# A change to a kernel

A Trainium2 kernel in raw Bass. Each change is traced through the code before it is run; then its result is given, and at the end why.

## The inputs

From the reference program:

~~~python
kernel_name = 'mk_vit_tower_postln_d4_tok_img768_r4_2fa9ba'
~~~

The reference program's inputs, by name, type and shape:

~~~text
x: float32 [64, 3, 96, 96]
L0_tok_W_proj: float32 [192, 768]
L0_tok_b_proj: float32 [192]
L0_attn_W_up: float32 [192, 576]
L0_attn_conv_w: float32 [288, 1, 4]
L0_attn_conv_b: float32 [288]
L0_attn_Wq: float32 [288, 288]
L0_attn_Wk: float32 [288, 288]
L0_attn_Wv: float32 [288, 288]
L0_attn_Wi: float32 [864, 8]
L0_attn_bi: float32 [8]
L0_attn_Wf: float32 [864, 8]
L0_attn_bf: float32 [8]
L0_attn_norm_w: float32 [288]
L0_attn_skip: float32 []
L0_attn_W_down: float32 [288, 192]
L0_ffn_w_in: float32 [1024, 192]
L0_ffn_g_in: float32 [192]
L0_ffn_w_out: float32 [192, 512]
L0_ffn_g_out: float32 [512]
L1_attn_w_qkv: float32 [576, 192]
L1_attn_b_qkv: float32 [576]
L1_attn_w_proj: float32 [192, 192]
L1_attn_b_proj: float32 [192]
L1_attn_projection: float32 [64, 16]
L1_ffn_ln1_g: float32 [192]
L1_ffn_ln1_b: float32 [192]
L1_ffn_qkv_w: float32 [192, 576]
L1_ffn_qkv_b: float32 [576]
L1_ffn_proj_w: float32 [192, 192]
L1_ffn_proj_b: float32 [192]
L1_ffn_ln2_g: float32 [192]
L1_ffn_ln2_b: float32 [192]
L1_ffn_gate_w: float32 [192, 8]
L1_ffn_w1: float32 [8, 192, 768]
L1_ffn_b1: float32 [8, 768]
L1_ffn_w2: float32 [8, 768, 192]
L1_ffn_b2: float32 [8, 192]
L2_attn_W_mem: float32 [192, 204]
L2_attn_conv_k: float32 [4, 1, 204]
L2_attn_W_q: float32 [192, 768]
L2_attn_theta_d_raw: float32 [1, 1, 12, 16, 4]
L2_attn_decay_slopes: float32 [12]
L2_attn_score_scale: float32 [12]
L2_attn_tanh_scale: float32 [12]
L2_attn_W_re: float32 [12, 16, 96]
L2_attn_W_im: float32 [12, 16, 96]
L2_attn_norm_scale: float32 [1, 1, 12, 16]
L2_attn_gate_W: float32 [192, 12]
L2_attn_gate_b: float32 [12]
L2_attn_skip_down_W: float32 [192, 48]
L2_attn_skip_up_W: float32 [48, 1152]
L2_attn_highway_scale: float32 [1, 1, 12, 1]
L2_attn_out_W: float32 [576, 192]
L2_ffn_gate_w: float32 [16, 192]
L2_ffn_shared_wg: float32 [2, 192, 768]
L2_ffn_shared_wu: float32 [2, 192, 768]
L2_ffn_shared_wd: float32 [2, 768, 192]
L2_ffn_wg: float32 [16, 192, 768]
L2_ffn_wu: float32 [16, 192, 768]
L2_ffn_wd: float32 [16, 768, 192]
L3_attn_w_in: float32 [576, 192]
L3_attn_w_out: float32 [192, 192]
L3_ffn_router_w: float32 [192, 8]
L3_ffn_wi: float32 [8, 192, 768]
L3_ffn_wo: float32 [8, 768, 192]
~~~

## The kernel

This version passes the check below. Parts that the changes do not touch are left out, as marked.

~~~python
from contextlib import ExitStack
import concourse.bass as bass
from concourse import mybir
F32 = mybir.dt.float32
BF16 = mybir.dt.bfloat16
ALU = mybir.AluOpType
ACT = mybir.ActivationFunctionType
AX = mybir.AxisListType.X
AXY = mybir.AxisListType.XY
D = 192
CH = 96
IMG = 36
T = 3 * IMG
NT = 22
G = 2
NP = NT // G
C = G * T
# ... lines 18 to 20 left out
BLOCK = 128
# ... lines 22 to 24 left out
class Lane:
# ... lines 26 to 31 left out
    def then(self, ins, sem=None):
        if sem is None:
# ... lines 34 to 43 left out
class Stage:
    def __init__(self, nc, name, cst):
        self.nc, self.name, self.ctx = nc, name, ExitStack()
        self.psum, self.bank, self.cst = cst.get("psum"), 0, cst
        self.own, self.before = [], cst.get("semaphores", [])
# ... lines 49 to 54 left out
    def sb(self, name, shape, dt=F32):
        return self.ctx.enter_context(self.nc.sbuf_tensor(f"{self.name}_{name}", shape, dt))
    def ps(self, shape):
        size = 1
        for n in shape[1:]:
            size *= n
        banks = self.psum[:, self.bank:self.bank + size // 512, :].rearrange("p a n -> p (a n)")
        self.bank += size // 512
        assert self.bank <= 8
        if len(shape) == 3:
            return banks.rearrange("p (a b) -> p a b", b=shape[2])
        return banks.rearrange("p (a b c) -> p a b c", b=shape[2], c=shape[3])
# ... lines 67 to 85 left out
        self.nc, self.ctx, self.cst = nc, ExitStack(), cst
        self.A, self.plans = A, plans
# ... lines 88 to 98 left out
    def sb(self, name, shape, dt=F32):
        return self.ctx.enter_context(self.nc.sbuf_tensor(f"ahead_{self.key}_{name}", shape, dt))
def bcast(ap, n):
    return bass.AP(tensor=ap.tensor, offset=ap.offset, ap=[[0, n]] + list(ap.ap))
def credit(eng, *sems):
    for s in sems:
        eng.sem_inc(s, 1)
def fetch(pool, h, hx, it, done, fetched):
    pool.wait_ge(done, it + 1)
    pool.tensor_copy(hx[:], h[:, bass.ds(it * G, G), :]).then_inc(fetched, 1)
def turn_pair(pe, out, hx, ident):
    for c in range(2):
        for u in range(G):
            last = pe.transpose(out[0:CH, c, u * T:(u + 1) * T], hx[:, u, c * CH:(c + 1) * CH], ident[0:T, 0:T])
    return last
# ... lines 114 to 119 stand in the diff
    then(dve.tensor_tensor(tmp, tmp, v, ALU.mult))
    then(dve.tensor_scalar(tmp, tmp, -0.5, 1.5, ALU.mult, ALU.add))
    then(dve.tensor_tensor(r, r, tmp, ALU.mult))
class Norm:
    def __init__(self, S, h, hx):
        self.h, self.hx, self.count = h, hx, NP + 1
        self.st = S.sb("nst", [T, NT, 6])
# ... lines 127 to 129 left out
    def add(self, L, y, x=None):
        dve = L.eng
        L.then(dve.tensor_tensor(self.h[:, bass.ds(L.it * G, G), :], (x or self.hx)[:], y, ALU.add))
        L.end()
        for u in range(G):
            t = bass.ds(L.it * G + u, 1)
            ins = dve.bn_stats(self.st[:, t, :].rearrange("p a n -> p (a n)"), self.h[:, t, :].rearrange("p a n -> p (a n)"))
        ins.then_inc(self.done, 1)
    def finish_vector(self, dve, eps=LN_EPS):
        dve.wait_ge(self.done, self.count)
        for t in range(NT):
            ins = dve.bn_aggr(self.mv[:, t, :], self.st[:, t, :])
# ... lines 142 to 153 left out
class TileLane(Lane):
    def __init__(self, eng, chain, it, u):
        self.eng, self.chain, self.n, self.it, self.u = eng, chain, 0, it, u
        self.now, self.last = eng.snap(it * G + u + 1), None
    def settle(self):
        if self.last:
            self.eng.wait_ge(*self.last)
            self.last = None
def step(lanes, make, sem=None, need=()):
    for L in lanes:
        L.need(*need)
        L.settle()
        ins = make(L.u)
        if sem is None:
# ... lines 168 to 170 left out
        else:
            ins.then_inc(sem, 1)
            L.last = (sem, L.now)
class TileNorm(Norm):
# ... lines 175 to 177 left out
    def add(self, L, y, x=None):
# ... lines 179 to 183 left out
        dve.bn_stats(self.st[:, t, :].rearrange("p a n -> p (a n)"), ht).then_inc(self.done, 1)
def fetch_tile(pool, h, hx, it, u, done, fetched):
    pool.wait_ge(done, it * G + u + 1)
    pool.tensor_copy(hx[:, u, :], h[:, bass.ds(it * G + u, 1), :].rearrange("p a n -> p (a n)")).then_inc(fetched, 1)
def fetch_tiles(pool, h, hx, read, fetched):
    for u in range(G):
        pool.tensor_copy(hx[:, u, :], h[:, u, :]).then_inc(fetched, 1)
    with pool.Fori(1, NP) as it:
        for u in range(G):
            for r in read:
                pool.wait_ge(r, it * G + (u + 1 - G))
            pool.tensor_copy(hx[:, u, :], h[:, bass.ds(it * G + u, 1), :].rearrange("p a n -> p (a n)")).then_inc(fetched, 1)
# ... lines 196 to 205 left out
        py = S.ps([128, 4, 512])
        s_w, s_x0, s_x1, s_y, s_h = S.sems("w", "x0", "x1", "y", "h")
# ... lines 208 to 236 left out
def weights_mlstm(S, A):
    NH, DH, INNER, MC = 8, 36, 288, 3
# ... lines 239 to 276 left out
def stage_mlstm(nc, A, h, cst):
    NH, DH, INNER, MC = 8, 36, 288, 3
    QS = DH ** -0.5
    ident, cmask = cst["ident"], cst["cmask"]
    with Stage(nc, "ml", cst) as S:
        (wup, wq, wk, wv, wqT, wkT, wvT, wgq, wgk, wgv, wd, cw, cb, nw, skip, bif, first0, firstneg, negsel) = cst["ahead"]["ml"]
        wg = S.sb("wg", [CH, 2, MC, 64])
        maskb = S.sb("maskb", [T, 4, T], BF16)
        identb = S.sb("identb", [T, T], BF16)
        hx = S.sb("hx", [T, G, D])
        hT = S.sb("hT", [CH, G, 2, T])
# ... lines 288 to 304 left out
        P0, P1, P2, P3 = [S.ps([128, G, 512]) for i in range(4)]
# ... lines 306 to 311 left out
        with nc.Block() as block:
# ... lines 313 to 415 left out
            def _(act):
                with act.Fori(0, NP) as it:
                    lanes = [TileLane(act, s_act[u], it, u) for u in range(G)]
                    for u, L in enumerate(lanes):
                        L.need(p_hT)
                        act.copy(hT[:, u], cut(P0, u, 2, T)).then_inc(c_hT, 1)
                    for u, L in enumerate(lanes):
                        L.need(p_xz)
                        act.copy(xm[:, u], cut(P1, u, MC, T)).then_inc(c_xm, 1)
                    for u, L in enumerate(lanes):
                        act.activation(sz[:, u], cut(P2, u, MC, T), ACT.Silu).then_inc(c_sz, 1)
                    for u, L in enumerate(lanes):
                        L.need(c_conv)
                        act.activation(xs[:, u], xc[:, u], ACT.Silu).then_inc(c_xs, 1)
# ... lines 430 to 435 left out
                    for u, L in enumerate(lanes):
                        L.need(p_qk)
                        act.copy(qT[:, u], cut(P0, u, 4, T, 128)).then_inc(c_q, 1)
# ... lines 439 to 457 left out
            def _(dve):
# ... lines 459 to 462 left out
                dve.tensor_copy(identb[:], ident[0:T, 0:T]).then_inc(s_m, 1)
                dve.wait_ge(p_wg, 1)
                dve.tensor_copy(wg[:].rearrange("p a m n -> p (a m n)"), P0[0:CH, 0, 0:2 * MC * 64]).then_inc(s_m, 1)
# ... lines 466 to 540 left out
def stage_bitffn(nc, A, h, cst):
    FF = 512
    BF = mybir.dt.bfloat16
    with Stage(nc, "bf", cst) as S:
        w1 = S.sb("w1", [CH, 2, 2 * FF])
# ... lines 546 to 554 left out
        hx = S.sb("hx", [T, G, D])
        xn = S.sb("xn", [T, G, D])
        xb = S.sb("xb", [T, G, D], BF)
        xT = S.sb("xT", [CH, G, 2, T], BF)
# ... lines 559 to 562 left out
        sg = S.sb("sg", [T, G, FF])
        sc = S.sb("sc", [T, 10, G])
        norm = TileNorm(S, h, hx)
        P0, P1, P2, P3 = [S.ps([128, 2, 512]) for i in range(4)]
# ... lines 567 to 570 left out
        with nc.Block() as block:
# ... lines 572 to 587 left out
            def _(pe):
# ... lines 589 to 591 left out
                pe.matmul(P0[:, 1, 0:1], ones[:], wsum[:, 1:2], start=True, stop=True).then_inc(w_sum, 1)
# ... lines 593 to 620 left out
            def _(act):
                with act.Fori(0, NP) as it:
                    lanes = [TileLane(act, None, it, u) for u in range(G)]
                    for u, L in enumerate(lanes):
                        L.need(s_hx)
                        act.activation(xn[:, u, :], hx[:, u, :], ACT.Square, accum_out=sc[:, 0, u:u + 1]).then_inc(q1_sum, 1)
# ... lines 627 to 629 left out
                    for u, L in enumerate(lanes):
                        L.need(p_xT)
                        act.copy(xT[:, u], P3[0:CH, u, 0:2 * T].rearrange("p (c n) -> p c n", c=2)).then_inc(c_xT, 1)
                    for u, L in enumerate(lanes):
                        L.need(p_h)
                        act.activation(sg[:, u, :], [P0, P1][u][0:T, 1, :], ACT.Silu, scale=sc[:, 2, u:u + 1]).then_inc(c_sg, 1)
# ... lines 636 to 654 left out
                then(dve.tensor_copy(idb[:], cst["ident"][0:T, 0:T]))
# ... lines 656 to 714 left out
def stage_performer(nc, A, h, cst):
    NH, DH, M, QG = 12, 16, 64, 4
    ident, same = cst["ident"], cst["same"]
    with Stage(nc, "pf", cst) as S:
        (wqk, bqk, wv, bv, wo, bo, proj) = cst["ahead"]["pf"]
        hx = S.sb("hx", [T, G, D])
        hb = S.sb("hb", [T, G, D])
        hT = S.sb("hT", [CH, G, 2, T])
# ... lines 723 to 728 left out
        on = S.sb("on", [T, G, D])
        oT = S.sb("oT", [CH, G, 2, T])
        norm = TileNorm(S, h, hx)
        P0, P1, P2, P3 = [S.ps([128, G, 512]) for i in range(4)]
# ... lines 733 to 743 left out
        with nc.Block() as block:
# ... lines 745 to 754 left out
            def _(pe):
# ... lines 756 to 770 left out
                with pe.Fori(0, NP) as it:
                    lanes = [TileLane(pe, None, it, u) for u in range(G)]
                    for u, L in enumerate(lanes):
                        L.need(s_hx)
                        turn_tile(pe, P3, hx, u, ident).then_inc(p_hT, 1)
# ... lines 776 to 802 left out
                    for u, L in enumerate(lanes):
                        L.need(c_on)
                        turn_tile(pe, P3, on, u, ident).then_inc(p_oT, 1)
# ... lines 806 to 811 left out
            def _(act):
                act.wait_ge(s_w, 1)
                with act.Fori(0, NP) as it:
                    lanes = [TileLane(act, s_act[u], it, u) for u in range(G)]
                    for u, L in enumerate(lanes):
                        L.need(p_hT)
                        act.copy(hT[:, u], cut(P3, u, 2, CH)).then_inc(c_hT, 1)
# ... lines 819 to 837 left out
            def _(dve):
# ... lines 839 to 841 left out
                with dve.Fori(0, NP) as it:
# ... lines 843 to 860 left out
                    for g in range(NG):
                        for u in range(G):
# ... lines 863 to 865 left out
                            dve.tensor_tensor(aa[:, u, g % 2], cut([P0, P1][g % 2], u, 3), same[:, 0:3, :], ALU.mult).then_inc(c_a, 1)
# ... lines 867 to 879 left out
        self.st = S.sb(name + "_st", [T, NT, 6])
# ... lines 881 to 883 left out
        ins = dve.bn_stats(self.st[:, t, :], self.src[:, t, :])
# ... lines 885 to 927 left out
def stage_attention(nc, A, h, cst):
    NH, DH = 12, 16
    ident, smask, side = cst["ident"], cst["smask"], cst["side"]
    NG = 4
    with Stage(nc, "at", cst) as S:
        (wqk, bqk, wv, bv, wo, bo, lg, lb) = cst["ahead"]["at"]
        mv = S.sb("mv", [T, NT, 2])
        hx = S.sb("hx", [T, G, D])
        hb = S.sb("hb", [T, G, D])
        xn = S.sb("xn", [T, G, D])
        hT = S.sb("hT", [CH, G, 2, T])
# ... lines 939 to 945 left out
        on = S.sb("on", [T, G, D])
        oT = S.sb("oT", [CH, G, 2, T])
        before = Moments(S, "before", h, mv)
        after = Moments(S, "after", side, cst["mv"])
        P0, P1, P2, P3 = [S.ps([128, G, 512]) for i in range(4)]
# ... lines 951 to 960 left out
        with nc.Block() as block:
# ... lines 962 to 973 left out
            def _(pe):
# ... lines 975 to 995 left out
                with pe.Fori(0, NP) as it:
                    lanes = [TileLane(pe, None, it, u) for u in range(G)]
                    for u, L in enumerate(lanes):
                        L.need(c_xn)
                        turn_tile(pe, P3, xn, u, ident).then_inc(p_hT, 1)
# ... lines 1001 to 1020 left out
                    for u, L in enumerate(lanes):
                        L.need(c_on)
                        turn_tile(pe, P3, on, u, ident).then_inc(p_oT, 1)
# ... lines 1024 to 1029 left out
            def _(act):
                act.wait_ge(s_w, 1)
                before.scalar(act)
                with act.Fori(0, NP) as it:
                    lanes = [TileLane(act, None, it, u) for u in range(G)]
                    for u, L in enumerate(lanes):
                        L.need(p_hT)
                        act.copy(hT[:, u], cut(P3, u, 2, CH)).then_inc(c_hT, 1)
# ... lines 1038 to 1043 left out
                    for g in range(NG + 1):
# ... lines 1045 to 1054 left out
                        for u in range(G):
                            if g:
# ... lines 1057 to 1059 left out
                                act.copy(pT[:, u], cut(P1, u, 3)).then_inc(c_t, 1)
# ... lines 1061 to 1065 left out
            def _(dve):
                dve.wait_ge(s_w, 1)
                before.vector(dve)
                with dve.Fori(0, NP) as it:
                    lanes = [TileLane(dve, s_dve[u], it, u) for u in range(G)]
                    for u, L in enumerate(lanes):
                        L.need(s_hx)
                        normed_tile(L, xn, hx, mv, lg, lb, c_xn)
                        dve.tensor_tensor(hb[:, u], hx[:, u], bo[:], ALU.add)
                    for u, L in enumerate(lanes):
                        L.need(p_qkv)
                        for m in range(3):
                            ins = dve.tensor_scalar(qk[:, u, m, :], cut(P0, u, 3, 128)[:, m, :], bqk[:, m:m + 1], None, ALU.add)
# ... lines 1079 to 1097 left out
                    for u, L in enumerate(lanes):
                        L.need(p_y)
                        dve.tensor_tensor(side[:, bass.ds(it * G + u, 1), :].rearrange("p a n -> p (a n)"), hb[:, u],
                                          P0[0:T, u, 0:D], ALU.add).then_inc(s_done, 1)
                dve.wait_ge(s_done, NT + 2)
                after.vector(dve)
def make_route(kind):
    E, TOP = {"gelu": (8, 2), "swiglu": (16, 2), "relu": (8, 1)}[kind]
    def stage_route(nc, A, h, cst):
# ... lines 1107 to 1116 stand in the diff
            sc = S.sb("sc", [T, 4, NT])
            ga = S.sb("ga", [T, NT, E])
            gb = S.sb("gb", [T, NT, E])
            if gelu:
                xn = S.sb("xn", [T, G, D])
                lg = S.sb("lg", [T, D])
                lb = S.sb("lb", [T, D])
                b2 = S.sb("b2", [8, D])
                gT = S.sb("gT", [8, 2, 4 * T])
            else:
                xn = hx
            P0, P1, P2, P3 = [S.ps([128, 2, 512]) for i in range(4)]
# ... lines 1129 to 1135 stand in the diff
            groups = [range(t, min(t + 4, NT)) for t in range(0, NT, 4)]
            def tile(x, it, u):
                return x[:, bass.ds(it * G + u, 1), :].rearrange("p a n -> p (a n)")
            with nc.Block() as block:
                @block.sync
                def _(sp):
                    S.clear_before(sp)
                    load(sp, s_w, loads)
# ... lines 1144 to 1146 left out
                def _(pool):
                    credit(pool, s_done)
                    credit(pool, s_done)
                    with pool.Fori(0, NP) as it:
                        for u in range(G):
                            fetch_tile(pool, side if gelu else h, hx, it, u, s_done, s_hx)
                @block.tensor
                def _(pe):
                    pe.wait_ge(s_w, 16 * len(loads))
                    with pe.Fori(0, NP) as it:
# ... lines 1157 to 1168 stand in the diff
                            if g >= 2:
                                pe.wait_ge(c_b, g - 1)
                            for i, t in enumerate(tiles):
                                ins = pe.transpose(P0[0:8, g % 2, i * T:(i + 1) * T], ga[:, t, :], ident[0:T, 0:T])
                            ins.then_inc(p_g, 1)
# ... lines 1174 to 1180 left out
                def _(act):
                    if kind == "swiglu":
                        with act.Fori(0, NP) as it:
                            for u in range(G):
                                act.wait_ge(c_T, it * G + u + 1)
                                act.copy(xT[:, :, bass.ds((it * G + u) * T, T)], hT[:, u]).then_inc(c_xT, 1)
                    act.wait_ge(c_d, 1)
                    if gelu:
                        act.activation(sc[:, 1, :], sc[:, 0, :], ACT.Exp).then_inc(c_e, 1)
                        for g, tiles in enumerate(groups):
# ... lines 1191 to 1193 left out
                            act.copy(gT[:, g % 2, 0:len(tiles) * T], P0[0:8, g % 2, 0:len(tiles) * T]).then_inc(c_gT, 1)
# ... lines 1195 to 1197 left out
                def _(dve):
                    dve.wait_ge(s_w, 16 * len(loads))
                    with dve.Fori(0, NP) as it:
                        lanes = [TileLane(dve, s_dve[u], it, u) for u in range(G)]
                        if gelu:
                            for u, L in enumerate(lanes):
                                L.need(s_hx)
                                normed_tile(L, xn, hx, mv, lg, lb, c_xn)
                                dve.tensor_copy(tile(side, it, u), xn[:, u])
                                L.end()
# ... lines 1208 to 1214 stand in the diff
                                L.need(c_xT)
                            dve.tensor_copy(tile(lo, it, u), P1[0:T, u, 0:E]).then_inc(s_done, 1)
                    dve.wait_ge(s_done, NT + 2)
                    K = Chain(dve, v)
                    def wide(x):
# ... lines 1220 to 1262 left out
    E, top = {"gelu": (8, 2), "swiglu": (16, 2), "relu": (8, 1)}[kind]
# ... lines 1264 to 1271 left out
def make_dispatch(kind):
    E, TOP = {"gelu": (8, 2), "swiglu": (16, 2), "relu": (8, 1)}[kind]
    NB = block_count(kind)
    def stage_dispatch(nc, A, h, cst):
        picks, slots, owner = cst["picks"], cst["slots"], cst["owner"]
        rows = cst["side"] if kind == "gelu" else h
        with Stage(nc, "dp_" + kind, cst) as S:
            iota = S.sb("iota", [T, 16])
            before = S.sb("before", [T, T])
# ... lines 1281 to 1284 left out
            base = S.sb("base", [T, NT + 1, E])
# ... lines 1286 to 1292 left out
            loads = [(iota[:], A["iota"][:, 0]), (before[:], A["before"]), (ones[:], A["ones"][0:T, 0:T]),
                     (blocks[:], A["blocks"][:, :, 0:E])]
            with nc.Block() as block:
# ... lines 1296 to 1300 left out
                def _(dve):
                    V = Chain(dve, v)
                    dve.wait_ge(s_w, 16 * len(loads))
# ... lines 1304 to 1335 left out
                def _(pe):
                    pe.wait_ge(s_w, 16 * len(loads))
# ... lines 1338 to 1355 left out
            s_add, s_shared = S.sems("add", "shared")
# ... lines 1357 to 1376 left out
                        dve.tensor_tensor(h[:], h[:], cst["side"][:], ALU.add).then_inc(s_shared, 1)
# ... lines 1378 to 1390 left out
DEEP = 3
def down_width(kind):
    return 6 * D + (6 if kind == "gelu" else 0)
def make_resident(kind):
    E = {"gelu": 8, "swiglu": 16, "relu": 8}[kind]
# ... lines 1396 to 1399 left out
def make_blocks(kind):
    NB = block_count(kind)
    HID, KC = 768, 6
    glu = kind == "swiglu"
    PARTS_UP = 2 if glu else 1
    UP = HID * PARTS_UP
    E = {"gelu": 8, "swiglu": 16, "relu": 8}[kind]
# ... lines 1407 to 1412 left out
    def stage_blocks(nc, A, h, cst):
        ident, owner = cst["ident"], cst["owner"]
        w2all = cst["ahead"]["w2" + kind]
        with Stage(nc, "bl_" + kind, cst) as S:
            w1 = S.sb("w1", [128, DEEP, UP + UP // 2])
# ... lines 1418 to 1420 left out
            hid = S.sb("hid", [128, 2, KC, BLOCK])
            sg = S.sb("sg", [128, 2, 3, BLOCK])
            y = S.sb("y", [128, 2, D])
            banks = [S.ps([128, 2, 512]) for j in range(2)]
            dn = S.ps([128, 2, 512])
            tp = S.ps([128, 2, 512])
            s_w = S.sems(*(f"w1{i}" for i in range(DEEP)))
            s_x = S.sems(*(f"x{i}" for i in range(DEEP)))
            s_st = S.sems("st0", "st1")
            s_all, s_w2, p_T, c_T, s_up, s_silu, s_hid, s_dn, c_y = S.sems(*"all w2 p_T c_T up silu hid dn c_y".split())
# ... lines 1431 to 1436 left out
            with nc.Block() as block:
                @block.sync
                def _(sp):
                    def fetch_block(n):
                        if n >= DEEP:
                            sp.wait_ge(p_T, n - DEEP + 1)
                        sp.dma_start(xr[:, n % DEEP], cst["xs"][n * BLOCK:(n + 1) * BLOCK]).then_inc(s_x[n % DEEP], 16)
                        e = bass.ds(sp.value_load(owner[0:1, n:n + 1], min_val=0, max_val=E - 1), 1)
                        if n >= DEEP:
                            sp.wait_ge(s_up, HALF * (n - DEEP + 1))
                        sp.dma_start(w1[:, n % DEEP], A[kind + "_w1"][e].rearrange("e p n -> (e p) n")).then_inc(s_w[n % DEEP], 16)
# ... lines 1448 to 1461 left out
                def _(pool):
                    pool.wait_ge(s_all, 1)
                    for n in range(NB):
                        e = bass.ds(pool.value_load(owner[0:1, n:n + 1], min_val=0, max_val=E - 1), 1)
                        if n >= DEEP:
                            pool.wait_ge(s_dn, n - DEEP + 1)
                        pool.tensor_copy(w2[:, n % DEEP], w2all[:, e, :].rearrange("p e n -> p (e n)")).then_inc(s_w2, 1)
                @block.tensor
                def _(pe):
                    def turn(n):
                        pe.wait_ge(s_x[n % DEEP], arrivals(n))
                        if n >= 2:
                            pe.wait_ge(c_T, n - 1)
                        x = xr[:, n % DEEP]
                        pe.transpose(tp[:, n % 2, 0:BLOCK], x[:, 0:128], ident[:])
                        pe.transpose(tp[:, n % 2, BLOCK:2 * BLOCK], x[:, 64:192], ident[:]).then_inc(p_T, 1)
                    def rise(n):
                        pe.wait_ge(s_w[n % DEEP], arrivals(n))
                        pe.wait_ge(c_T, n + 1)
                        w = w1[:, n % DEEP]
                        for j in range(HALF):
                            if glu and n:
                                pe.wait_ge(s_hid, (n - 1) * 2 + j + 1)
                            if not glu and n >= 2:
                                pe.wait_ge(s_hid, n - 1)
                            for i, pair in enumerate(tiles_of_half(j)):
                                for side, (part, m) in enumerate(pair):
                                    o = part * HID + m * 128
                                    pe.matmul(up_tile(n, j, i, side), w[:, o:o + 128], xt[:, n % 2, side, :], start=True, stop=False)
                                o = UP + (3 * j + i) * 128
                                for side in range(2):
                                    r = slice(64 - 64 * side, 128 - 64 * side)
                                    ins = pe.matmul(up_tile(n, j, i, side), w[r, o:o + 128], xt[r, n % 2, 1 - side, :], start=False, stop=True)
                            ins.then_inc(s_up, 1)
                    def fall(n):
                        pe.wait_ge(s_w2, n + 1)
                        pe.wait_ge(s_hid, HALF * (n + 1))
                        if n >= 2:
                            pe.wait_ge(c_y, n - 1)
                        for k in range(KC):
                            ins = pe.matmul(dn[:, n % 2, 0:D], hid[:, n % 2, k, :], w2[:, n % DEEP, k * D:(k + 1) * D],
                                            start=(k == 0), stop=(k == KC - 1))
                        ins.then_inc(s_dn, 1)
# ... lines 1505 to 1514 left out
                def _(act):
                    for n in range(NB):
                        if kind == "gelu":
                            act.wait_ge(s_w2, n + 1)
                        for j in range(HALF):
                            act.wait_ge(s_up, HALF * n + j + 1)
                            if glu:
                                if n:
                                    act.wait_ge(s_hid, (n - 1) * 2 + j + 1)
                                act.activation(sg[:, j], bank_pair(n, j)[:, 0, 0:3 * BLOCK].rearrange("p (i n) -> p i n", i=3),
                                               ACT.Silu).then_inc(s_silu, 1)
                                continue
                            if n >= 2:
                                act.wait_ge(s_dn, n - 1)
                            if kind == "relu":
                                for side in range(2):
                                    ins = act.activation(hid[:, n % 2, side:KC:2, :],
                                                         bank_pair(n, j)[:, side, 0:3 * BLOCK].rearrange("p (i n) -> p i n", i=3), ACT.Relu)
                            else:
                                for i, pair in enumerate(tiles_of_half(j)):
                                    for side, (_, m) in enumerate(pair):
                                        ins = act.activation(hid[:, n % 2, m, :], up_tile(n, j, i, side), ACT.Gelu,
                                                             bias=w2[:, n % DEEP, 6 * D + m:6 * D + m + 1])
                            ins.then_inc(s_hid, 1)
                @block.vector
                def _(dve):
                    def turned(n):
                        dve.wait_ge(p_T, n + 1)
                        if n >= 2:
                            dve.wait_ge(s_up, HALF * (n - 1))
                        dve.tensor_copy(xt[:, n % 2].rearrange("p k n -> p (k n)"), tp[:, n % 2, 0:2 * BLOCK]).then_inc(c_T, 1)
                    def multiply(n):
                        if not glu:
                            return
                        for j in range(2):
                            dve.wait_ge(s_silu, n * 2 + j + 1)
                            if n >= 2:
                                dve.wait_ge(s_dn, n - 1)
                            dve.tensor_tensor(hid[:, n % 2, 3 * j:3 * j + 3, :], sg[:, j],
                                              bank_pair(n, j)[:, 1, 0:3 * BLOCK].rearrange("p (i n) -> p i n", i=3), ALU.mult).then_inc(s_hid, 1)
                    def lay(n):
                        dve.wait_ge(s_dn, n + 1)
                        if n >= 2:
                            dve.wait_ge(s_st[n % 2], 16 * (n // 2))
                        dve.tensor_copy(y[:, n % 2], dn[:, n % 2, 0:D]).then_inc(c_y, 1)
                    turned(0)
                    turned(1)
                    multiply(0)
                    for n in range(NB):
                        if n + 2 < NB:
                            turned(n + 2)
                        if n + 1 < NB:
                            multiply(n + 1)
                        lay(n)
    return stage_blocks
def stage_shared(nc, A, h, cst):
    HID, KC = 768, 6
# ... lines 1572 to 1578 stand in the diff
        up = [S.ps([128, 6, 256]) for j in range(2)]
        dn = S.ps([128, 2, 2, 256])
        s_w = S.sems("w0", "w1")
        s_up, s_silu, s_hid, s_dn, s_acc = S.sems("up", "silu", "hid", "dn", "acc")
        with nc.Block() as block:
# ... lines 1584 to 1592 stand in the diff
            def _(pool):
# ... lines 1594 to 1668 stand in the diff
    def then(self, ins):
        self.n += 1
        ins.then_inc(self.sem, 1)
        self.eng.wait_ge(self.sem, self.n)
def weights_spectral(S, A):
    NH, DH, M, NM, KQ = 12, 16, 4, 204, 6
# ... lines 1675 to 1680 left out
    wg = S.sb("wg", [CH, 2, NH])
# ... lines 1682 to 1694 left out
    bufs = (wm, ck, wq, wg, wsd, wsu, hws, wbd, wo, tri, ta, slope, dist, ssc, tsc, nsc, gbi)
    return bufs, [
        (wm[:], A["sp_wm"].rearrange("(k p) n -> p k n", p=CH)), (ck[:], bcast(A["sp_ck"], CH)),
        (wq[:], A["sp_wq"].rearrange("(k p) n -> p k n", p=CH)),
        (wg[:], A["sp_wg"].rearrange("(k p) n -> p k n", p=CH)),
# ... lines 1700 to 1707 left out
def stage_spectral(nc, A, h, cst):
# ... lines 1709 to 1712 left out
    ident = cst["ident"]
    with Stage(nc, "sp", cst) as S:
        (wm, ck, wq, wg, wsd, wsu, hws, wbd, wo, tri, ta, slope, dist, ssc, tsc, nsc, gbi) = cst["ahead"]["sp"]
# ... lines 1716 to 1720 left out
        hx = S.sb("hx", [T, G, D])
# ... lines 1722 to 1962 left out
def stage_quantised(nc, A, h, cst):
    NH, DH, TT = 12, 16, NT * T
    BF = mybir.dt.bfloat16
    RMAX = bass.bass_isa.ReduceOp.max
    ident, side = cst["ident"], cst["side"]
    with Stage(nc, "qa", cst) as S:
# ... lines 1969 to 1975 left out
        E = S.sb("E", [T, NT, 432])
        vb = S.sb("vb", [T, NT, D], BF)
        hx = S.sb("hx", [T, G, D])
        hT = S.sb("hT", [CH, G, 2, T])
# ... lines 1980 to 2012 left out
        with nc.Block() as block:
# ... lines 2014 to 2021 left out
            def _(pool):
                def maximum(n, first, count):
                    pool.wait_ge(s_max, n + 1)
                    pool.partition_all_reduce(gm[:, first:first + count], pm[:, first:first + count], 128, RMAX).then_inc(s_gp, 1)
# ... lines 2026 to 2042 left out
            def _(pe):
                pe.wait_ge(s_w, 16 * 4)
                pe.wait_ge(s_ready, READY_W)
                with pe.Fori(0, NP) as it:
                    lanes = [TileLane(pe, None, it, u) for u in range(G)]
                    for u, L in enumerate(lanes):
                        L.need(s_hx)
                        turn_tile(pe, PD, hx, u, ident).then_inc(p_hT, 1)
# ... lines 2051 to 2113 left out
            def _(act):
                with act.Fori(0, NP) as it:
                    lanes = [TileLane(act, None, it, u) for u in range(G)]
                    for u, L in enumerate(lanes):
                        L.need(p_hT)
                        act.copy(hT[:, u], cut(PD, u, 2, CH)).then_inc(c_hT, 1)
# ... lines 2120 to 2315 left out
def run_part(nc, A, h, cst, part):
    ahead, stages = part
# ... lines 2318 to 2323 left out
def tower(nc, A, out, h_in=None):
    cst = {}
    with Stage(nc, "tower", cst) as S:
        cst["semaphores"] = []
        h = S.sb("h", [T, NT, D])
        cst |= {"ident": S.sb("ident", [128, 128]), "cmask": S.sb("cmask", [T, 4, T]), "same": S.sb("same", [T, 4, T]),
               "smask": S.sb("smask", [T, 4, T])}
        loaded = ["ident", "cmask", "same", "smask"]
        cst["psum"] = S.ctx.enter_context(nc.psum_tensor("psum", [128, 8, 512], F32))
        cst["side"] = S.sb("side", [T, NT, D])
        cst["xs"] = nc.dram_tensor("rows_in", (MAXB * BLOCK, D), F32, kind="Internal").ap()
        cst["ys"] = nc.dram_tensor("rows_out", (MAXB * BLOCK, D), F32, kind="Internal").ap()
# ... lines 2336 to 2342 stand in the diff
        zeros = S.sb("zeros", [128, D])
        cst["sent"], cst["sent_count"] = S.sem("sent"), 0
        cst["came"], cst["came_count"] = S.sem("came"), 0
        cst["got"] = S.sems(*(f"got{i}" for i in range(WAY)))
        cst["semaphores"] = []
        with nc.Block() as block:
# ... lines 2349 to 2352 left out
            def _(sp):
# ... lines 2354 to 2357 left out
                if h_in is not None:
# ... lines 2359 to 2361 left out
        for part in PARTS:
            run_part(nc, A, h, cst, part)
# ... lines 2364 to 2368 left out
def tiles_of(tokens):
    import numpy as np
    t = np.asarray(tokens).reshape(64 * IMG, -1)
    return np.concatenate([t[:21 * T].reshape(21, T, -1), t[None, 61 * IMG:64 * IMG]])
def spread(w, axis, width, to):
    import numpy as np
    w = np.moveaxis(np.asarray(w), axis, -1)
    g = w.reshape(w.shape[:-1] + (-1, width))
    out = np.zeros(g.shape[:-1] + (to,), np.float32)
    out[..., :width] = g
    return np.moveaxis(out.reshape(w.shape[:-1] + (-1,)), -1, axis)
def layout(I):
    import numpy as np
    A = {}
    p = np.asarray(I["x"]).reshape(64, 3, 6, 16, 6, 16).transpose(0, 2, 4, 1, 3, 5).reshape(64 * IMG, 768)
    A["xT"] = tiles_of(p).reshape(NT * T, 768).T
# ... lines 2385 to 2388 left out
    same = n[:, None] // IMG == n[None, :] // IMG
# ... lines 2390 to 2399 left out
    A["ml_wqT"], A["ml_wkT"], A["ml_wvT"] = A["ml_wq"].T, A["ml_wk"].T, np.asarray(A["ml_wv"]).T
# ... lines 2401 to 2407 left out
    A["ml_cw"] = np.asarray(I["L0_attn_conv_w"]).reshape(288, 4)
    A["ml_cb"] = np.asarray(I["L0_attn_conv_b"]).reshape(3, CH).T
    A["ml_nw"] = np.asarray(I["L0_attn_norm_w"]).reshape(3, CH).T
    A["ml_skip"] = np.asarray(I["L0_attn_skip"]).reshape(1)
# ... lines 2412 to 2416 left out
    w, b = np.asarray(I["L1_attn_w_qkv"]).T, np.asarray(I["L1_attn_b_qkv"])
    A["pf_wqk"] = spread(w[:, 0:384], 1, 16, 32)
    A["pf_bqk"] = spread(b[0:384], 0, 16, 32).reshape(6, 128).T
# ... lines 2420 to 2426 left out
    w, b = np.asarray(I["L1_ffn_qkv_w"]), np.asarray(I["L1_ffn_qkv_b"])
    A["at_wqk"] = spread(w[:, 0:384], 1, 16, 32)
    A["at_bqk"] = spread(b[0:384], 0, 16, 32).reshape(6, 128).T
    A["at_wv"], A["at_bv"] = w[:, 384:], b[384:]
    A["at_wo"], A["at_bo"] = I["L1_ffn_proj_w"], I["L1_ffn_proj_b"]
# ... lines 2432 to 2440 stand in the diff
    def packed(*parts):
        parts = [np.asarray(p) for p in parts]
        if len(parts) == 2:
            sides = [p.reshape(len(p), D, 6, 128) for p in parts]
            top = np.concatenate([parts[0][:, 0:128], parts[1][:, 64:192]], 2)
        else:
            tiles = parts[0].reshape(len(parts[0]), D, 6, 128)
            sides = [tiles[:, :, 0::2], tiles[:, :, 1::2]]
            top = np.stack([sides[0][:, 0:128], sides[1][:, 64:192]], 3).reshape(len(tiles), 128, -1)
        tail = np.concatenate([s[:, r].reshape(len(s), 64, -1) for s, r in zip(sides[::-1], (slice(0, 64), slice(128, 192)))], 1)
        return np.concatenate([top, tail], 2)
    A["gelu_w1"] = packed(I["L1_ffn_w1"])
# ... lines 2453 to 2459 stand in the diff
    A["sp_wq"] = np.asarray(I["L2_attn_W_q"]).reshape(D, 384, 2).transpose(0, 2, 1).reshape(D, 768)
    A["sp_wg"], A["sp_gb"] = I["L2_attn_gate_W"], I["L2_attn_gate_b"]
    A["sp_wsd"], A["sp_wsu"] = I["L2_attn_skip_down_W"], I["L2_attn_skip_up_W"]
    A["sp_hw"] = np.asarray(I["L2_attn_highway_scale"]).reshape(12)
    bd = np.zeros((3, 128, 384), np.float32)
# ... lines 2465 to 2472 left out
    A["sp_theta"] = np.asarray(I["L2_attn_theta_d_raw"]).reshape(768)
# ... lines 2474 to 2476 left out
    A["sp_ns"] = np.asarray(I["L2_attn_norm_scale"]).reshape(D)
    w = np.asarray(I["L3_attn_w_in"]).T
    A["qa_wi"] = np.concatenate([spread(w[:, 0:384], 1, 16, 32), w[:, 384:]], 1)
    A["qa_wo"] = np.asarray(I["L3_attn_w_out"]).T
# ... lines 2481 to 2483 left out
def kernel(**inputs):
# ... lines 2485 to 2489 left out
    A = {k: nc.dram_tensor("in_" + k, v.shape, F32, kind="ExternalInput").ap() for k, v in arrays.items()}
# ... lines 2491 to 2493 left out
    o = np.asarray(r.results[0]["out"])
    return np.concatenate([o[:21].reshape(63 * IMG, D), o[21, 2 * IMG:]]).reshape(64, IMG, D)
~~~

## The check

Each version is built for the chip and then run in the instruction-level simulator with its race detector on. The run must end, and the outputs must be finite and agree with the reference within bounds. A version can fail by a data race, a semaphore race, a deadlock, NaN or inf, wrong values, a read of memory that it has not written, or a refusal by the build. The simulator fills memory that was never written with NaN and refuses most reads of bytes that still belong to an earlier tile.

## Change 1, to the kernel above

~~~diff
--- before.py
+++ after.py
@@ -114,6 +114,10 @@
 def turn_tile(pe, out, hx, u, ident):
     for c in range(2):
         last = pe.transpose(out[0:CH, u, c * T:(c + 1) * T], hx[:, u, c * CH:(c + 1) * CH], ident[0:T, 0:T])
+    return last
+def turn_lapped(pe, out, hx, u, ident):
+    for c in range(2):
+        last = pe.transpose(out[:, u, c * T:(c + 1) * T], hx[:, u, 64 * c:64 * c + 128], ident[0:T, 0:T])
     return last
 def polish(dve, then, r, v, tmp):
     then(dve.tensor_tensor(tmp, r, r, ALU.mult))
@@ -1107,10 +1111,10 @@
         ident, side, mv, picks, gates, xT = [cst[k] for k in ("ident", "side", "mv", "picks", "gates", "xT")]
         gelu = kind == "gelu"
         with Stage(nc, "rt_" + kind, cst) as S:
-            wg = S.sb("wg", [CH, 2, E])
+            wg = S.sb("wg", [128, 2, E])
             iota = S.sb("iota", [T, 16])
             hx = S.sb("hx", [T, G, D])
-            hT = S.sb("hT", [CH, G, 2, T])
+            hT = S.sb("hT", [128, G, 2, T])
             lo = S.sb("lo", [T, NT, E])
             top = S.sb("top", [T, NT, 8])
             idx = S.sb("idx", [T, NT, 8], mybir.dt.uint32)
@@ -1129,7 +1133,7 @@
             (s_w, s_hx, s_done, c_xn, p_T, c_T, c_xT, p_l, v, c_d, c_e, c_g, p_g, c_gT, p_b, c_b) = S.sems(
                 *"w hx done c_xn p_T c_T c_xT p_l v c_d c_e c_g p_g c_gT p_b c_b".split())
             s_dve = S.sems("dve0", "dve1")
-            loads = [(wg[:], A[kind + "_gate"].rearrange("(k p) n -> p k n", p=CH)),
+            loads = [(wg[:, 0], A[kind + "_gate"][0:128]), (wg[64:128, 1], A[kind + "_gate"][128:D]),
                      (iota[:], A["iota"][:, 0])]
             if gelu:
                 loads += [(lg[:], bcast(A["gelu_g"], T)), (lb[:], bcast(A["gelu_b"], T)), (b2[:], A["gelu_b2"])]
@@ -1157,12 +1161,11 @@
                         lanes = [TileLane(pe, None, it, u) for u in range(G)]
                         for u, L in enumerate(lanes):
                             L.need(c_xn if gelu else s_hx)
-                            turn_tile(pe, P0, xn, u, ident).then_inc(p_T, 1)
+                            turn_lapped(pe, P0, xn, u, ident).then_inc(p_T, 1)
                         for u, L in enumerate(lanes):
                             L.need(c_T)
-                            for k in range(2):
-                                ins = pe.matmul(P1[0:T, u, 0:E], hT[:, u, k, :], wg[:, k, :], start=(k == 0), stop=(k == 1))
-                            ins.then_inc(p_l, 1)
+                            pe.matmul(P1[0:T, u, 0:E], hT[:, u, 0, :], wg[:, 0, :], start=True, stop=False)
+                            pe.matmul(P1[0:T, u, 0:E], hT[64:128, u, 1, :], wg[64:128, 1, :], start=False, stop=True).then_inc(p_l, 1)
                     if gelu:
                         pe.wait_ge(c_g, 1)
                         for g, tiles in enumerate(groups):
@@ -1208,7 +1211,7 @@
                                 dve.tensor_tensor(tile(h, it, u), tile(h, it, u), hx[:, u], ALU.add)
                         for u, L in enumerate(lanes):
                             L.need(p_T)
-                            dve.tensor_copy(hT[:, u], P0[0:CH, u, 0:2 * T].rearrange("p (k n) -> p k n", k=2)).then_inc(c_T, 1)
+                            dve.tensor_copy(hT[:, u], P0[:, u, 0:2 * T].rearrange("p (k n) -> p k n", k=2)).then_inc(c_T, 1)
                         for u, L in enumerate(lanes):
                             L.need(p_l)
                             if kind == "swiglu":
@@ -1572,7 +1575,7 @@
     N = 2
     xT, side = cst["xT"], cst["side"]
     with Stage(nc, "shared", cst) as S:
-        w1 = [S.sb(f"w1{x}", [CH, 2, 2 * HID]) for x in range(N)]
+        w1 = [S.sb(f"w1{x}", [128, 3 * HID]) for x in range(N)]
         w2 = [S.sb(f"w2{x}", [128, KC, D]) for x in range(N)]
         hid = S.sb("hid", [128, 2, KC, C])
         sg = S.sb("sg", [128, 2, 3, C])
@@ -1584,9 +1587,8 @@
             @block.sync
             def _(sp):
                 S.clear_before(sp)
-                credit(sp, s_hid, s_dn, s_acc)
                 for x in range(N):
-                    sp.dma_start(w1[x][:].rearrange("p k n -> p (k n)"), A["shared_w1"][x]).then_inc(s_w[x], 16)
+                    sp.dma_start(w1[x][:], A["shared_w1"][x]).then_inc(s_w[x], 16)
                     sp.dma_start(w2[x][:].rearrange("p k n -> p (k n)"), A["shared_w2"][x]).then_inc(s_w[x], 16)
                 S.load_ahead(sp)
             @block.gpsimd
@@ -1594,75 +1596,71 @@
                 send_rows(pool, cst, h, 2)
             @block.tensor
             def _(pe):
-                def rise(n, p, x, cols):
+                def rise(n):
+                    x, cols = n // NP, slice(n % NP * C, n % NP * C + C)
+                    w = w1[x]
+                    pe.wait_ge(s_w[x], 32)
                     for j in range(2):
-                        pe.wait_ge(s_hid, n * 2 + 1 if p is None else n * 2 + j)
+                        if n:
+                            pe.wait_ge(s_hid, (n - 1) * 2 + j + 1)
                         for i in range(3):
+                            m = (3 * j + i) * 128
                             for part in range(2):
-                                o = part * HID + (3 * j + i) * 128
-                                for k in range(2):
-                                    ins = pe.matmul(up[j][:, part * 3 + i, 0:C], w1[x][:, k, o:o + 128],
-                                                    xT[:, k, cols], start=(k == 0), stop=(k == 1))
+                                o = part * HID + m
+                                pe.matmul(up[j][:, part * 3 + i, 0:C], w[:, o:o + 128], xT[:, part, cols], start=True, stop=False)
+                            for part in range(2):
+                                r = slice(64 - 64 * part, 128 - 64 * part)
+                                ins = pe.matmul(up[j][:, part * 3 + i, 0:C], w[r, 2 * HID + m:2 * HID + m + 128],
+                                                xT[r, 1 - part, cols], start=False, stop=True)
                         ins.then_inc(s_up, 1)
-                def fall(n, b, x, first=False):
-                    pe.wait_ge(s_hid, n * 2 + 3)
-                    pe.wait_ge(s_acc, n + 1 if first else n)
+                def fall(n):
+                    x, b = n // NP, n % 2
+                    pe.wait_ge(s_hid, n * 2 + 2)
+                    if n >= 2:
+                        pe.wait_ge(s_acc, n - 1)
                     for u in range(G):
                         for k in range(KC):
                             ins = pe.matmul(dn[0:T, b, u, 0:D], hid[:, b, k, u * T:(u + 1) * T], w2[x][:, k, :],
                                             start=(k == 0), stop=(k == KC - 1))
                     ins.then_inc(s_dn, 1)
-                for x in range(N):
-                    base = x * NP
-                    pe.wait_ge(s_w[x], 32)
-                    rise(base, None, x, slice(0, C))
-                    with pe.Fori(0, NP // 2) as q:
-                        n = pe.snap(q * 2 + base)
-                        rise(n + 1, 1, x, bass.ds(q * (2 * C) + C, C))
-                        fall(n, 0, x, True)
-                        rise(n + 2, 1, x, bass.ds(q * (2 * C) + 2 * C, C))
-                        fall(n + 1, 1, x)
-                    fall(base + NP - 1, 0, x)
+                rise(0)
+                for n in range(N * NP):
+                    if n + 1 < N * NP:
+                        rise(n + 1)
+                    fall(n)
             @block.scalar
             def _(act):
-                def bend(n, first=False):
+                for n in range(N * NP):
                     for j in range(2):
                         act.wait_ge(s_up, n * 2 + j + 1)
-                        act.wait_ge(s_hid, n * 2 + (1 if first else j))
+                        if n:
+                            act.wait_ge(s_hid, (n - 1) * 2 + j + 1)
                         act.activation(sg[:, j], up[j][:, 0:3, 0:C], ACT.Silu).then_inc(s_silu, 1)
-                for x in range(N):
-                    bend(x * NP, True)
-                    with act.Fori(0, NP // 2) as q:
-                        n = act.snap(q * 2 + x * NP)
-                        bend(n + 1, True)
-                        bend(n + 2)
             @block.vector
             def _(dve):
-                def multiply(n, b, first=False):
+                def multiply(n):
                     for j in range(2):
                         dve.wait_ge(s_silu, n * 2 + j + 1)
-                        dve.wait_ge(s_dn, n + 1 if first else n)
-                        dve.tensor_tensor(hid[:, b, 3 * j:3 * j + 3, :], sg[:, j], up[j][:, 3:6, 0:C], ALU.mult).then_inc(s_hid, 1)
-                def gather(n, b, pair, x):
-                    dve.wait_ge(s_dn, n + 2)
-                    dve.wait_ge(s_acc, n + 1)
+                        if n >= 2:
+                            dve.wait_ge(s_dn, n - 1)
+                        dve.tensor_tensor(hid[:, n % 2, 3 * j:3 * j + 3, :], sg[:, j], up[j][:, 3:6, 0:C], ALU.mult).then_inc(s_hid, 1)
+                def gather(n):
+                    x, pair = n // NP, n % NP
+                    dve.wait_ge(s_dn, n + 1)
+                    if n:
+                        dve.wait_ge(s_acc, n)
                     for u in range(G):
-                        st = side[:, bass.ds(pair * G + u, 1), :].rearrange("p a n -> p (a n)")
+                        st = side[:, pair * G + u, :]
                         if x == 0:
-                            ins = dve.tensor_scalar(st, dn[0:T, b, u, 0:D], 1.0 / N, None, ALU.mult)
+                            ins = dve.tensor_scalar(st, dn[0:T, n % 2, u, 0:D], 1.0 / N, None, ALU.mult)
                         else:
-                            ins = dve.scalar_tensor_tensor(st, dn[0:T, b, u, 0:D], 1.0 / N, st, ALU.mult, ALU.add)
+                            ins = dve.scalar_tensor_tensor(st, dn[0:T, n % 2, u, 0:D], 1.0 / N, st, ALU.mult, ALU.add)
                     ins.then_inc(s_acc, 1)
-                for x in range(N):
-                    base = x * NP
-                    multiply(base, 0, True)
-                    with dve.Fori(0, NP // 2) as q:
-                        n = dve.snap(q * 2 + base)
-                        multiply(n + 1, 1, True)
-                        gather(n, 0, q * 2, x)
-                        multiply(n + 2, 0)
-                        gather(n + 1, 1, q * 2 + 1, x)
-                    gather(base + NP - 1, 0, NP - 1, x)
+                multiply(0)
+                for n in range(N * NP):
+                    if n + 1 < N * NP:
+                        multiply(n + 1)
+                    gather(n)
 class Chain:
     def __init__(self, eng, sem, n=0):
         self.eng, self.sem, self.n = eng, sem, n
@@ -2336,7 +2334,7 @@
         cst["slots"] = S.sb("slots", [T, 2, NT], mybir.dt.uint32)
         cst["owner"] = S.sb("owner", [1, MAXB], mybir.dt.int32)
         cst["picks"] = S.sb("picks", [T, NT, 2])
-        cst["xT"] = S.sb("xT", [CH, 2, NT * T])
+        cst["xT"] = S.sb("xT", [128, 2, NT * T])
         cst["gates"] = S.sb("gates", [T, NT, 2])
         cst["mv"] = S.sb("mv", [T, NT, 2])
         s_c, s_z, s_clean, s_out = S.sems("const", "zeros", "clean", "out")
@@ -2432,9 +2430,6 @@
     A["at_g"], A["at_b"] = I["L1_ffn_ln1_g"], I["L1_ffn_ln1_b"]
     A["gelu_g"], A["gelu_b"], A["gelu_b2"] = I["L1_ffn_ln2_g"], I["L1_ffn_ln2_b"], I["L1_ffn_b2"]
     A["gelu_gate"] = I["L1_ffn_gate_w"]
-    def up(*parts):
-        w = np.concatenate([np.asarray(p) for p in parts], 2)
-        return w.reshape(len(w), 2, CH, -1).transpose(0, 2, 1, 3).reshape(len(w), CH, -1)
     def down(w):
         w = np.asarray(w)
         return w.reshape(len(w), 6, 128, D).transpose(0, 2, 1, 3).reshape(len(w), 128, -1)
@@ -2453,7 +2448,7 @@
     A["gelu_w2"] = np.concatenate([down(I["L1_ffn_w2"]), np.asarray(I["L1_ffn_b1"]).reshape(8, 6, 128).transpose(0, 2, 1)], 2)
     A["swiglu_gate"] = I["L2_ffn_gate_w"].T
     A["swiglu_w1"], A["swiglu_w2"] = packed(I["L2_ffn_wg"], I["L2_ffn_wu"]), down(I["L2_ffn_wd"])
-    A["shared_w1"], A["shared_w2"] = up(I["L2_ffn_shared_wg"], I["L2_ffn_shared_wu"]), down(I["L2_ffn_shared_wd"])
+    A["shared_w1"], A["shared_w2"] = packed(I["L2_ffn_shared_wg"], I["L2_ffn_shared_wu"]), down(I["L2_ffn_shared_wd"])
     A["relu_gate"] = I["L3_ffn_router_w"]
     A["relu_w1"], A["relu_w2"] = packed(I["L3_ffn_wi"]), down(I["L3_ffn_wo"])
     A["sp_wm"], A["sp_ck"] = I["L2_attn_W_mem"], np.asarray(I["L2_attn_conv_k"]).reshape(4, 204)
~~~

### Trace

1. Hunks in order.
- `turn_lapped` is added: two transposes of columns `64*c:64*c+128` into 128 output partitions.
- Route: `wg` and `hT` grow to 128 partitions. The `wg` load splits into two DMAs. PE uses `turn_lapped` on P0 and two matmuls into P1. The DVE copy takes all partitions of P0.
- Shared stage: `w1` becomes `[128, 3*HID]`, and the credits on `s_hid`, `s_dn`, `s_acc` go. The PE, ACT and DVE loops are unrolled over `n` = 0..21 with new thresholds, and the tail matmuls use half the rows.
- `cst["xT"]` gets 128 partitions. `up(...)` in `layout` is removed, and `shared_w1` is built by `packed`.

2. Route transposes. For c=0 the input is `hx[:, u, 0:128]`, for c=1 it is `hx[:, u, 64:192]`; D is 192, so both stay inside. The output `P0[:, u, c*T:(c+1)*T]` is 128 x 108 at columns 0..107 and 108..215 of bank u. Does the DVE copy read unwritten PSUM? It reads `P0[:, u, 0:2 * T]`, columns 0..215 over 128 partitions, exactly what the two transposes wrote. The increment sits on the second transpose, and the Trainium skill's tensor-engine page says matmuls complete in program order, so `L.need(p_T)` covers both.

3. Route matmul. `hT[:, u, 0]` holds dims 0..127 and `hT[64:128, u, 1]` holds dims 128..191. `wg[:, 0]` receives gate rows 0..127; `wg[64:128, 1]` receives rows 128..191, which is 64 rows on each side of that DMA. The sum covers each dim once. `wg[0:64, 1]` is never loaded; is it read? The second matmul names `wg[64:128, 1, :]` only, so no NaN enters. Both operands start at partition 64 with 64 rows, the form already used in `rise` of the blocks stage. `start=True, stop=False` then `start=False, stop=True` write the same columns of bank u of P1, with nothing between them.

4. Load count. `loads` gains one entry. PE and DVE wait `16 * len(loads)`, which follows it. The body of `load` is left out; nothing printed fixes the count at the old number.

5. `xT`. ACT does `act.copy(xT[:, :, bass.ds(...)], hT[:, u])`, now 128 x 2 x 108 on both sides. So `xT[:, 0]` is dims 0..127 and `xT[:, 1]` is dims 64..191, all written by 22 tiles. The overwrite of `hT` in the next trip stays behind `L.need(p_l)` and, for swiglu, `L.need(c_xT)`; neither line goes away.

6. `packed` with two parts of (2, 192, 768). `top` joins gate rows 0..127 and up rows 64..191: (2, 128, 1536). `tail` zips reversed sides: up rows 0..63 go first, gate rows 128..191 second, giving (2, 128, 768). The total is 2304 columns, equal to 3*768, so the DMA into `w1[x][:]` matches in shape.

7. Shared products. For part 0, main is `w[:, m:m+128]` with `xT[:, 0]` (dims 0..127); the tail has `r = slice(64, 128)`, gate rows 128..191, with `xT[64:128, 1]`, dims 128..191. For part 1, main is up rows 64..191 with `xT[:, 1]`; the tail has r = 0:64, up rows 0..63, with `xT[0:64, 0]`, dims 0..63. Each is complete. Tail column `2 * HID + m` with m=(3j+i)*128 agrees with the six 128-wide chunks.

8. Two accumulation groups are now open together: does one `start=True` clear the other's bits? `up[j]` is `[128, 6, 256]`, two slots per 2 KiB bank. The PSUM page says such a start clears the written bits over the whole bank. Pairs (i, 3+i): (0,3) are banks 0 and 1; (1,4) are banks 0 and 2; (2,5) are banks 1 and 2. The two open groups never share a bank. Slot 1's start clears bank 0 only after slot 0 has finished, and finished data stays. The tails for rows 64..127 and 0..63 also write different banks, so disjoint row tiles do not meet in one bank.

9. Semaphores from zero. `multiply(n)` adds two to `s_hid`, `fall` one to `s_dn`, `gather` one to `s_acc`.
- Start: rise(0) needs only `s_w[0]` at 32, two DMAs of 16. ACT n=0 needs `s_up` 1 and 2; multiply(0) brings `s_hid` to 2. rise(1) waits 1 and 2; fall(0) waits 2 and makes `s_dn` 1. multiply(1) brings `s_hid` to 4 without needing `s_dn`; gather(0) waits `s_dn` 1 and makes `s_acc` 1.
- Middle, n=11: rise(11) waits `s_w[1]` 32 and `s_hid` 21, 22, from multiply(10). PE issued fall(9) before it. multiply(11) waits `s_dn` 10, reached by fall(9). fall(11) waits `s_hid` 24 and `s_acc` 10, from gather(9), which DVE does before multiply(11).
- Last: fall(21) waits `s_hid` 44 and `s_acc` 20; gather(21) waits `s_dn` 22 and `s_acc` 21. All are reached, so no cycle appears.

10. Reuse without the credits. `up[j]`: PE's wait at `(n-1)*2+j+1` follows multiply(n-1, j), which itself waited `s_silu`, so ACT's read is covered too. `sg[:, j]`: ACT waits that same value. `hid[:, n%2]`: `s_dn >= n-1` means fall(n-2) is done. `dn` bank n%2: `s_acc >= n-1` means gather(n-2) is done. `side` at x=1 rereads what gather(n-11) wrote; `s_acc >= n` covers it on the same engine.

11. Collisions. `up` takes 3+3 banks and `dn` 2: eight. ACT reads slots 0..2 (banks 0, 1) and DVE slots 3..5 (banks 1, 2); bank 1 is shared, but multiply waits `s_silu` for the same j, and the next ACT read of `up[j]` comes after `s_up`, itself after `s_hid`. Each semaphore has one incrementing engine apart from `s_w`, whose only wait asks for the full 32.

12. Space and names. `w1` shrinks from 3072 to 2304 floats per buffer; the other buffers keep their per-partition size. No printed call of the removed `up(...)` remains, and `packed` is defined before `shared_w1`. Other uses of `cst["xT"]` in left-out lines cannot be checked.

13. No fault was found. The riskiest access is the interleaved accumulation in `up[j]`, closed by `part * 3 + i` placing the open pair in different banks. The forecast is that the version should pass.

Verdict before the run: it passes the check (chance of passing: 91 in 100).

### Result

The version failed with a data race.

~~~text
PsumBankConflict: PSUM bank conflict (core 0): PE WRITE(psum) and the earlier PE WRITE(psum) both use PSUM bank 1, partitions 0-31, and nothing orders them: the earlier instruction is PE instruction #6817 and engine PE is only synchronized with PE instructions through #6813. PSUM collision: two Tensor Engine matmuls from different row tiles (stationary operands at SBUF partitions 0 and 64, tiling mode 64x128) write the same PSUM bank quadrant (partitions 0-127 and 0-127) without ordering. The PE array runs different row tiles of one tiling mode concurrently; on trn2 this is NRT error 1004 (PSUM_COLLISION) at 4 or more fp32 columns per matmul and silently wrong sums at 1-2 columns.
Prior Instruction I-8443 :  PE Matmult out=[dt.float32@psum_set+768:[[4096, 128], [1, 216]]] in=[dt.float32@tower_xT_set:[[4752, 64], [1, 216]], dt.float32@shared_w10_set+1536:[[2304, 64], [1, 128]]] start_tensor_calc=False stop_tensor_calc=True tile_size=(64, 128) tile_position=(0, 0) 
Current Instruction I-8450 :  PE Matmult out=[dt.float32@psum_set+512:[[4096, 128], [1, 216]]] in=[dt.float32@tower_xT_set+306504:[[4752, 64], [1, 216]], dt.float32@shared_w10_set+149248:[[2304, 64], [1, 128]]] start_tensor_calc=False stop_tensor_calc=True tile_size=(64, 128) tile_position=(64, 0) 
~~~

## Trying a fix

The message names two tail matmuls of `rise` in `up[0]`, PSUM bank 1. Offset 768 is slot 3 (`part` 1, `i` 0), stationary rows 0..63; offset 512 is slot 2 (`part` 0, `i` 2), rows 64..127. Step 8 compared only the pair open at one `i`; across `i`, slots 2 and 3 share a bank. `up[1]` repeats this. Queue order does not separate row tiles, and the line with `w[r, 2 * HID + m:...]` brought them in. Between trips, `s_hid` already orders them through `s_up`. A repair must complete slot 3's tail before slot 2's. Separate banks per part would need four per `j`, eight for `up`, plus two for `dn`: ten of eight. A semaphore from one tail to the other keeps the layout.

~~~diff
--- before.py
+++ after.py
@@ -1583,5 +1583,5 @@
         dn = S.ps([128, 2, 2, 256])
         s_w = S.sems("w0", "w1")
-        s_up, s_silu, s_hid, s_dn, s_acc = S.sems("up", "silu", "hid", "dn", "acc")
+        s_up, s_silu, s_hid, s_dn, s_acc, s_lap = S.sems("up", "silu", "hid", "dn", "acc", "lap")
         with nc.Block() as block:
             @block.sync
@@ -1609,8 +1609,12 @@
                                 o = part * HID + m
                                 pe.matmul(up[j][:, part * 3 + i, 0:C], w[:, o:o + 128], xT[:, part, cols], start=True, stop=False)
+                            if i == 2:
+                                pe.wait_ge(s_lap, n * 2 + j + 1)
                             for part in range(2):
                                 r = slice(64 - 64 * part, 128 - 64 * part)
                                 ins = pe.matmul(up[j][:, part * 3 + i, 0:C], w[r, 2 * HID + m:2 * HID + m + 128],
                                                 xT[r, 1 - part, cols], start=False, stop=True)
+                            if i == 0:
+                                ins.then_inc(s_lap, 1)
                         ins.then_inc(s_up, 1)
                 def fall(n):
~~~

`s_lap` rises once per `(n, j)`, on slot 3's tail at `i` 0, and the wait for `n * 2 + j + 1` stands before slot 2's tail. The increment precedes its wait on the same engine, so no deadlock arises; the count ends at 44. Banks 0 and 2 each hold tails of one part only. The new risks are one more semaphore, likely cleared with the others, and a fault hidden in later stages; both look small. Chance of passing: 88 in 100.

The patched version passed the check.

The patched version passes; it was not run on a chip. The `s_lap` wait cures the fault, since slot 3's tail is complete before slot 2's starts. "A repair must complete slot 3's tail before slot 2's" is too strong: with the chunks in three groups of two, and one bank per part in each group, `up` needs six banks beside the two of `dn`, and no bank gets both row tiles. That `s_lap` is cleared was a guess at left-out lines.

## Why change 1 failed

The rule is in the message and on the Trainium skill's PSUM page: different row tiles may not write one bank × quadrant at the same time, and software has to order them. Before the change each product of `rise` read `CH` = 96 rows from partition 0, so no second row tile existed.

On a chip the harm is unclear: six matmuls, four of them 128-row, stand between the pair; not run.

The trace in hindsight. Step 8 went wrong. It concluded that the tails "write different banks, so disjoint row tiles do not meet in one bank". It compared only the two tails of the same `i`. Its own list names bank 1 for slot 3 and again for slot 2, and the failing version has no `wait_ge` inside the `i` loop.

Step 13 rested on that: it took `part * 3 + i` to close the risk, yet that index puts both row tiles in the middle bank. The written-bit argument in step 8 stands.

The comparison with `rise` of the blocks stage in step 3 holds for the route matmul, whose P1 banks get, in the printed lines, 64-row matmuls of one row tile only. It was not carried on to the shared stage: in the blocks stage `bank_pair(n, j)[:, side, ...]` shows each side in its own bank index, while `up_tile` itself is left out.

To carry over. When matmuls run in different row tiles of one tiling mode, list for every PSUM bank × quadrant all the row tiles that write it, across the whole loop and up to a wait on the earlier write's completion, not only within one accumulation pair; here three half-bank slots per part, laid one part after the other, put both row tiles in the middle bank.
